# A change to a kernel

A Trainium2 kernel in Tile for eight cores. Each change is traced through the code before it is run; then its result is given, and at the end why.

## The inputs

From the reference program:

~~~python
kernel_name = 'mk_xattn_seq_d1_seqx_r4_30b351'
~~~

The reference program's inputs, by name, type and shape, before any split over the cores:

~~~text
x: bfloat16 [128, 128, 320]
ctx_2048: bfloat16 [128, 128, 512]
L0_xattn_to_q_w: bfloat16 [320, 320]
L0_xattn_to_k_w: bfloat16 [512, 320]
L0_xattn_to_v_w: bfloat16 [512, 320]
L0_xattn_to_k_object_w: bfloat16 [512, 320]
L0_xattn_to_v_object_w: bfloat16 [512, 320]
L0_xattn_to_k_others_w: bfloat16 [512, 320]
L0_xattn_to_v_others_w: bfloat16 [512, 320]
L0_xattn_to_k_ip_w: bfloat16 [512, 320]
L0_xattn_to_v_ip_w: bfloat16 [512, 320]
L0_xattn_to_out_w: bfloat16 [320, 320]
L0_xattn_to_out_b: bfloat16 [320]
~~~

## The kernel

This version passes the check below.

~~~python
import itertools
from concourse import mybir, bass
from concourse.libnrt import get_dma_mask_from_physical, logical_to_physical_core_id, PhysicalAddress
from concourse.masks import make_identity
P = 128
BF = mybir.dt.bfloat16
F32 = mybir.dt.float32
AF = mybir.ActivationFunctionType
ALU = mybir.AluOpType
AX = mybir.AxisListType
NB, S, C, CA, H, D = 16, 128, 320, 512, 20, 16
SEGS = [(0, 77), (77, 81), (81, 85), (85, 128)]
PFX = "L0_xattn_to_"
WK = ["k_w", "k_object_w", "k_others_w", "k_ip_w"]
WV = ["v_w", "v_object_w", "v_others_w", "v_ip_w"]
NCHUNK = 8
PER = NB // NCHUNK
NLAND = 4
SEND, STORE = 17, 21
PE_SUM = 6
TR, OP, LATE = 13, 15, 8
PTB = (3, 3, 3)
MANUAL = {mybir.EngineType.SP, mybir.EngineType.Pool}
def input_shard_spec():
    return {}
def kernel(tc, ins, outs):
    nc = tc.nc
    x, ctx = ins["x"], ins["ctx_2048"]
    out = outs[0]
    ov = out.rearrange("b q c -> q b c")
    w = {k[len(PFX):]: v for k, v in ins.items() if k.startswith(PFX)}
    NG = NB // 4
    with (
        tc.sbuf_pool(name="const", bufs=1) as const,
        tc.sbuf_pool(name="big", bufs=1) as big,
        tc.sbuf_pool(name="work", bufs=2) as work,
        tc.psum_pool(name="ps", bufs=2) as ps,
    ):
        wq = const.tile([P, 6, C], BF, name="wq")
        wkv = [const.tile([P, 4, 2 * C], BF, name=f"wkv{s}") for s in range(4)]
        wo = const.tile([P, 3, C], BF, name="wo")
        bias = const.tile([P, C], BF, name="bias")
        xTs = [big.tile([P, 5, 256], BF, name=f"xT{g}") for g in range(NG)]
        cTs = [big.tile([P, 4, 512], BF, name=f"cT{g}") for g in range(NG)]
        vaug = [big.tile([P, 4, 4, H, D + 1], BF, name=f"vaug{i}") for i in range(2)]
        st = [big.tile([P, 4, H, D + 1], BF, name=f"st{i}") for i in range(2)]
        mine = [big.tile([P, PER, C], BF, name=f"mine{j}") for j in range(NCHUNK)]
        land = [big.tile([P, 7, PER, C], BF, name=f"land{j}") for j in range(NLAND)]
        ident = const.tile([P, P], BF, name="ident")
        mk = const.tile([P, 4], F32, name="mk")
        me = const.tile([P, 1], F32, name="me")
        mo = const.tile([P, 1], F32, name="mo")
        spsum = ps.tile([P, 2, 512], F32, name="s", tag="s")
        pid = nc.sync.partition_id()
        def load_xT(g):
            src = x[bass.ds(pid * NB + 4 * g, 4)].rearrange("b (i t) c -> (b i) (t c)", t=2)
            nc.sync.dma_start_transpose(out=xTs[g][:], in_=src)
        def load_cT(g):
            nc.sync.dma_start_transpose(out=cTs[g][:], in_=ctx[bass.ds(pid * NB + 4 * g, 4)].rearrange("b s c -> (b s) c"))
        def load_xn(g):
            xn = work.tile([P, 4, C], BF, name="xn")
            nc.sync.dma_start(out=xn[:], in_=x[bass.ds(pid * NB + 4 * g, 4)].rearrange("b q c -> q b c"))
            return xn
        def load_k(eng, s):
            eng.dma_start(out=wkv[s][:, :, 0:C], in_=w[WK[s]].rearrange("(k p) c -> p k c", p=P))
        def load_v(eng, s):
            eng.dma_start(out=wkv[s][:, :, C:2 * C], in_=w[WV[s]].rearrange("(k p) c -> p k c", p=P))
        qw, ow = w["q_w"], w["out_w"]
        nc.scalar.dma_start(out=wq[:, 0:2, :], in_=qw[0:256].rearrange("(k p) c -> p k c", p=P))
        nc.scalar.dma_start(out=wq[0:64, 2, :], in_=qw[256:320])
        nc.scalar.dma_start(out=wq[64:128, 3, :], in_=qw[0:64])
        nc.scalar.dma_start(out=wq[:, 4:6, :], in_=qw[64:320].rearrange("(k p) c -> p k c", p=P))
        load_k(nc.scalar, 0)
        load_xT(0)
        load_cT(0)
        for i in (3, 1, 2):
            load_k(nc.sync, i)
        for i in (0, 3, 1, 2):
            load_v(nc.sync, i)
        load_xT(1)
        load_cT(1)
        nc.sync.dma_start(out=wo[:, 0:2, :], in_=ow[0:256].rearrange("(k p) c -> p k c", p=P))
        nc.sync.dma_start(out=wo[0:64, 2, :], in_=ow[256:320])
        nc.sync.dma_start(out=wo[64:128, 2, :], in_=ow[256:320])
        nc.sync.dma_start(out=bias[:], in_=w["out_b"][:].unsqueeze(0).to_broadcast([P, C]))
        junk = const.tile([P, 512], BF, name="junk")
        nc.gpsimd.memset(junk[:], 0.0)
        nc.vector.memset(wq[64:128, 2, :], 0.0)
        nc.vector.memset(wq[0:64, 3, :], 0.0)
        nc.gpsimd.memset(mk[:], 1.0)
        nc.gpsimd.affine_select(out=mk[:], in_=mk[:], pattern=[[-32, 4]], compare_op=ALU.is_ge, fill=0.0, base=0, channel_multiplier=1)
        nc.gpsimd.affine_select(out=mk[:], in_=mk[:], pattern=[[32, 4]], compare_op=ALU.is_ge, fill=0.0, base=15, channel_multiplier=-1)
        nc.vector.tensor_reduce(out=me[:], in_=mk[:], axis=AX.X, op=ALU.add)
        nc.vector.tensor_scalar(mo[:], me[:], -1.0, 1.0, ALU.mult, ALU.add)
        make_identity(nc, ident[:])
        nc.vector.memset(vaug[0][:], 0.0)
        nc.vector.memset(st[0][:, :, :, D:D + 1], 1.0)
        nc.vector.memset(st[1][:, :, :, D:D + 1], 1.0)
        nc.gpsimd.memset(vaug[1][:], 0.0)
        def misc(shape, dt=F32):
            return ps.tile(shape, dt, name="m", tag="m")
        def proj(g, zs):
            xT, cT = xTs[g], cTs[g]
            if g not in res:
                q = work.tile([P, 5, 256], BF, name="q")
                ke = work.tile([P, 5, 256], BF, name="ke")
                ko = work.tile([P, 5, 256], BF, name="ko")
                kr = work.tile([P, 3, 512], BF, name="kr")
                res[g] = (q, ke, ko, vaug[g % 2], kr)
            q, ke, ko, va, kr = res[g]
            s1 = st[g % 2]
            nz = len(zs)
            nb, z0 = 2 * nz, zs[0]
            bsl = slice(z0, 4, 3 - nz)
            csl = slice(128 * z0, 128 * (z0 + nz))
            ks = {0: [(0, 0), (1, 1), (2, 2)], 1: [(3, 2), (4, 3), (5, 4)]}
            cv = cT[:].rearrange("p k (b s) -> p k b s", b=4)
            xv = xT[:].rearrange("p k (b i) -> p k b i", b=4)
            def kvproj(col):
                pk = misc([P, nb, 128])
                for s, (a, b) in enumerate(SEGS):
                    for k in range(4):
                        nc.tensor.matmul(pk[:, :, a:b], lhsT=wkv[s][:, k, col:col + 128], rhs=cv[:, k, bsl, a:b],
                                         start=k == 0, stop=k == 3)
                return pk
            def kvhalf(pk, i, col):
                for s, (a, b) in enumerate(SEGS):
                    for k in range(4):
                        for n in range(2):
                            nc.tensor.matmul(pk[64 * n:64 * n + 64, i, :, a:b], lhsT=wkv[s][:, k, col:col + 64],
                                             rhs=cv[:, k, 2 * n + z0:2 * n + z0 + nz, a:b], start=k == 0, stop=k == 3)
            for m in range(2):
                pq = misc([P, 2, nb, 64])
                for par in range(2):
                    for n, (kw, kx) in enumerate(ks[par]):
                        nc.tensor.matmul(pq[:, par], lhsT=wq[:, kw, m * 128:m * 128 + 128], rhs=xv[:, kx, bsl, :], start=n == 0, stop=n == 2)
                qv = q[:, 2 * m:2 * m + 2, csl].rearrange("p n (b i t) -> p t (n b) i", b=nz, t=2) if nz == 2 else \
                    q[:, 2 * m:2 * m + 2, csl].rearrange("p n (i t) -> p t n i", t=2)
                nc.scalar.copy(qv, pq[:])
                yield
            pq = misc([P, 2, nz, 64])
            for par in range(2):
                for n, (kw, kx) in enumerate(ks[par]):
                    for h in range(2):
                        nc.tensor.matmul(pq[64 * h:64 * h + 64, par], lhsT=wq[:, kw, 256:320],
                                         rhs=xv[:, kx, 2 * h + z0:2 * h + z0 + nz, :], start=n == 0, stop=n == 2)
            nc.scalar.copy(q[:, 4, csl].rearrange("p (b i t) -> p t b i", b=nz, t=2), pq[:])
            yield
            for m in range(2):
                pk = kvproj(128 * m)
                pv_ = pk[:].rearrange("p (n b) s -> p n (b s)", n=2)
                nc.scalar.activation(ke[:, 2 * m:2 * m + 2, csl], pv_, AF.Copy, scale=me[:])
                nc.vector.tensor_scalar(ko[:, 2 * m:2 * m + 2, csl], pv_, mo[:], None, ALU.mult)
                yield
            pk = misc([P, 2, nz, 128])
            kvhalf(pk, 0, 256)
            kvhalf(pk, 1, C)
            pf = pk[:].rearrange("p i b s -> p i (b s)")
            nc.scalar.activation(ke[:, 4, csl], pf[:, 0], AF.Copy, scale=me[:])
            nc.vector.tensor_scalar(ko[:, 4, csl], pf[:, 0], mo[:], None, ALU.mult)
            nc.scalar.copy(kr[:, 0, csl], pf[:, 1])
            yield
            for m in range(2):
                pk = kvproj(384 + 128 * m)
                nc.scalar.copy(kr[:, 1 + m, :].rearrange("p (n c) -> p n c", n=2)[:, :, csl], pk[:].rearrange("p (n b) s -> p n (b s)", n=2))
                yield
            for z in zs:
                tv = misc([P, 5, 128], BF)
                nc.tensor.transpose(tv[:, 0], kr[:, 0, z * 128:z * 128 + 128], ident[:])
                for n in range(2):
                    c0 = (2 * n + z) * 128
                    for m in range(2):
                        nc.tensor.transpose(tv[:, 1 + 2 * n + m], kr[:, 1 + m, c0:c0 + 128], ident[:])
                nc.vector.tensor_copy(s1[:, z:4:2, 0:4, 0:D], tv[:, 0].rearrange("p (b h d) -> p b h d", b=2, d=D))
                nc.vector.tensor_copy(s1[:, z:4:2, 4:H, 0:D], tv[:, 1:5].rearrange("p (b m) (h d) -> p b (m h) d", b=2, d=D))
                if z == zs[-1]:
                    for s, (lo, hi) in enumerate(SEGS):
                        nc.sync.dma_start(out=va[lo:hi, bsl, s], in_=s1[lo:hi, bsl])
                yield
        res, pts, xbs, ots, ons, tps = {}, {}, {}, {}, {}, {}
        def s_unit(t, u):
            g, p, n = t // 4, t // 2, t % 2
            z = p % 2
            b = z + 2 * n
            q, ke, ko, va, _ = res[g]
            if u == 1:
                return
            us = (2,) if u == 2 else (0, 1)
            w_ = 256 if u == 2 else 512
            sps = {v: ps.tile([P, 2, 512], F32, name="s", tag="s") for v in us}
            c0 = z * 128
            for m in ((2,) if u == 2 else (0, 1)):
                for e, kk in enumerate((ke, ko)):
                    for v in us:
                        for i in range(2):
                            r = 2 * (n if u == 2 else v) + i
                            rr = slice(32 * r, 32 * r + 32)
                            row = 4 if u == 2 else 2 * m + n
                            cc0 = (2 * (m % 2) + e) * 128
                            nc.tensor.matmul(sps[v][:, i, cc0:cc0 + 128], lhsT=kk[rr, row, c0:c0 + 128],
                                             rhs=q[rr, row, c0:c0 + 128], start=True, stop=True, tile_position=(32 * r, 0))
            for v in us:
                pt = work.tile([P, 2, w_], BF, name=f"pt{v}", bufs=PTB[v])
                nc.scalar.activation(pt[:], sps[v][:, :, 0:w_], AF.Exp, scale=0.25)
                pts[t, v] = pt
        def pv(t, gi):
            g, p, n = t // 4, t // 2, t % 2
            b = p % 2 + 2 * n
            va = res[g][3]
            if gi == 0:
                ons[p, n] = (work.tile([P, 4, C], BF, name="on", bufs=4), work.tile([P, 4 * H], F32, name="rl"))
            on, rl = ons[p, n]
            h0, nh = ((0, 7), (7, 7), (14, 6))[gi]
            o = ps.tile([P, 7, 4, D + 1], F32, name="o", tag="o")
            for j in range(nh):
                h = h0 + j
                m, r, e = h // 8, (h % 8) // 2, h % 2
                pt = pts[t, 2 if m == 2 else r // 2]
                cc0 = (2 * (m % 2) + e) * 128
                nc.tensor.matmul(o[:, j], lhsT=pt[:, r % 2, cc0:cc0 + 128], rhs=va[:, b, :, h, :], start=True, stop=True)
            rv = rl[:, 4 * h0:4 * (h0 + nh)].rearrange("p (h s) -> p h s", s=4)
            nc.vector.reciprocal(rv, o[:, 0:nh, :, D])
            nc.vector.tensor_tensor(on[:].rearrange("p s (h d) -> p h s d", d=D)[:, h0:h0 + nh],
                                    o[:, 0:nh, :, 0:D], rv.unsqueeze(3).to_broadcast([P, nh, 4, D]), ALU.mult)
            if gi == 2 and p < PE_SUM:
                t2 = work.tile([P, 2, C], BF, name="t2")
                nc.gpsimd.tensor_tensor(t2[:], on[:, 0:2], on[:, 2:4], ALU.add)
                os_ = work.tile([P, 1, C], BF, name="os", bufs=4)
                nc.gpsimd.tensor_tensor(os_[:, 0], t2[:, 0], t2[:, 1], ALU.add)
                ons[p, n] = (os_, rl)
        def trans(p):
            ot = work.tile([P, 5, 128], BF, name="ot")
            tp = ps.tile([P, 5, 128], BF, name="s", tag="s")
            for n in range(2):
                src = ons[p, n][0]
                for m in range(2):
                    nc.tensor.transpose(tp[:, 2 * n + m], src[:, 0, m * 128:m * 128 + 128], ident[:])
                nc.tensor.transpose(tp[64 * n:64 * n + 64, 4], src[:, 0, 256:320], ident[:])
            nc.vector.tensor_copy(ot[:], tp[:])
            ots[p] = ot
        def trans_sum(p, n):
            if n == 0:
                ots[p] = work.tile([P, 5, 128], BF, name="ot")
            ot, src = ots[p], ons[p, n][0]
            tp = ps.tile([P, 4, 128], F32, name="s", tag="s")
            for m in range(3):
                w_ = 128 if m < 2 else 64
                dst = tp[:, m] if m < 2 else tp[64 * n:64 * n + 64, 2]
                for k in range(4):
                    nc.tensor.matmul(dst, lhsT=src[:, k, m * 128:m * 128 + w_], rhs=ident[:], start=k == 0, stop=k == 3)
            nc.scalar.copy(ot[:, 2 * n:2 * n + 2], tp[:, 0:2])
            nc.scalar.copy(ot[64 * n:64 * n + 64, 4], tp[64 * n:64 * n + 64, 2])
        def oproj(p, ns=(0, 1)):
            g, z = divmod(p, 2)
            ot = ots[p]
            for n in ns:
                po = misc([P, C])
                rr = slice(64 * n, 64 * n + 64)
                nc.tensor.matmul(po[:], lhsT=ot[:, 2 * n], rhs=wo[:, 0], start=True, stop=False)
                nc.tensor.matmul(po[:], lhsT=ot[:, 2 * n + 1], rhs=wo[:, 1], start=False, stop=False)
                nc.tensor.matmul(po[:], lhsT=ot[rr, 4], rhs=wo[rr, 2], start=False, stop=True)
                nc.vector.tensor_tensor(mine[p][:, n], po[:], xbs[g][1][:, z + 2 * n], ALU.add)
        def residual_load(g):
            xbs[g] = (load_xn(g), work.tile([P, 4, C], F32, name="xb"))
        def residual(g, z):
            xn, xb = xbs[g]
            nc.gpsimd.tensor_tensor(xb[:, z:z + 3:2], xn[:, z:z + 3:2], bias[:].unsqueeze(1).to_broadcast([P, 2, C]), ALU.add)
        def obatches(r, j):
            b0 = r * NB + 4 * (j // 2) + j % 2
            return ov[:, b0:b0 + 3:2, :]
        def oothers(j, n):
            return out.rearrange("(r b) q c -> q r b c", r=8)[:, 1:8, 4 * (j // 2) + j % 2 + 2 * n, :]
        ENG = [mybir.EngineType.Pool, mybir.EngineType.SP]
        def send(cc, j, first):
            for arm in tc.SwitchCoreId(ENG, n=256):
                r = arm.logical % 8
                if r == 0:
                    if first:
                        cc.wait_entry_barrier(synchronizes=[])
                    nc.sync.dma_start(out=obatches(0, j), in_=mine[j][:])
                else:
                    ph = logical_to_physical_core_id(arm.logical - r, arm.pa.node_id, trn_type="TRN2")
                    pa = PhysicalAddress.from_phys(ph)
                    mask = get_dma_mask_from_physical(arm.pa.phys, ph)
                    cc.remote_dma(land[j % NLAND][:, r - 1], mine[j][:], remote_sem=cc.sems[j % NLAND],
                                  pid=pa.pnc, routing_id=pa.rid, dma_engine_mask=mask)
        def store(cc, j):
            l = land[j % NLAND]
            for arm in tc.SwitchCoreId(ENG, n=256):
                if arm.logical % 8 == 0:
                    cc.wait_inc(cc.sems[j % NLAND], 80, acquire=[l[:]])
                    for n in range(2):
                        nc.sync.dma_start(out=oothers(j, n), in_=l[:, :, n])
        NP = 2 * NG
        todo = {}
        def at(i, f, *a):
            todo.setdefault(i, []).append((f, a))
        for t in range(NB):
            b = 3 * t
            for u in range(3):
                at(b + u, s_unit, t, u)
                at(b + 3 + u, pv, t, u)
        for p in range(NP):
            b = 6 * p
            at(b + 4, residual, p // 2, p % 2)
            if p < PE_SUM:
                at(b + TR, trans, p)
                at(b + OP, oproj, p)
            else:
                for n in range(2):
                    at(b + 3 * n + LATE, trans_sum, p, n)
                    at(b + 3 * n + LATE + 1, oproj, p, (n,))
        last = max(todo)
        sched = tc.manual_schedule(engines=MANUAL)
        sched.__enter__()
        def warm(n):
            for _ in range(n):
                nc.tensor.matmul(spsum[:, 0, :], lhsT=junk[:, 0:128], rhs=junk[:], start=True, stop=True)
        warm(14)
        for n, _ in enumerate(proj(0, (0,))):
            if n < 3:
                warm(4)
        def gather(cc, j, first):
            late = j >= PE_SUM
            at(6 * j + (LATE + 4 if late else SEND), send, cc, j, first)
            at(6 * j + (LATE + 4 + 2 * (j < NCHUNK - 1) if late else STORE), store, cc, j)
        feed = iter(())
        def run(lo, hi):
            nonlocal feed
            for i in range(lo, hi):
                if i == 0:
                    feed = itertools.chain(proj(0, (1,)), proj(1, (0, 1)))
                if i == 12:
                    feed = proj(2, (0, 1))
                if i in (2, 6):
                    g = 2 + i // 6
                    load_xT(g)
                    load_cT(g)
                    residual_load(g - 2)
                if i == 24:
                    feed = itertools.chain(proj(3, (0,)), proj(3, (1,)))
                if i % 12 == 6 and 12 < i < 12 * NG - 12:
                    residual_load(i // 12 + 1)
                n = {0: 4, 1: 3, 2: 3}.get(i, 1) if i < 12 else 1
                for f, a in todo.get(i, ()):
                    f(*a)
                for _ in range(n):
                    next(feed, None)
        cut = 6 * (NLAND - 1) + STORE + 1
        assert cut <= 6 * NLAND + SEND
        run(0, 12)
        for g in range(NG):
            nc.gpsimd.tensor_copy(land[0][0:1, 0, 0, g:g + 1], xTs[g][0:1, 4, 0:1])
            nc.gpsimd.tensor_copy(land[0][0:1, 0, 1, g:g + 1], cTs[g][0:1, 3, 0:1])
        with tc.collective(replica_groups=[list(range(8))], shared_outs=[l[:] for l in land], sems=NLAND, alternate_barrier_sems=True) as cc:
            for j in range(NLAND):
                gather(cc, j, j == 0)
            run(12, cut)
        with tc.collective(replica_groups=[list(range(8))], shared_outs=[l[:] for l in land], sems=NLAND, alternate_barrier_sems=True) as cc:
            for j in range(NLAND, NCHUNK):
                gather(cc, j, j == NLAND)
            run(cut, last + 1)
        sched.__exit__(None, None, None)
~~~

## The check

Each version is built for the chip and then run in the instruction-level simulator with its race detector on. The run must end, and the outputs must be finite and agree with the reference within bounds. A version can fail by a data race, a semaphore race, a deadlock, NaN or inf, wrong values, a read of memory that it has not written, or a refusal by the build. The simulator fills memory that was never written with NaN and refuses most reads of bytes that still belong to an earlier tile. Tile gives a tile its slot at its first write; tiles of one tag take their slots in the order in which the code first writes them, while other ready work may be reordered; a deadlock over slots is found when the kernel is built.

## Change 1, to the kernel above

~~~diff
--- before.py
+++ after.py
@@ -9,7 +9,8 @@
 ALU = mybir.AluOpType
 AX = mybir.AxisListType
 NB, S, C, CA, H, D = 16, 128, 320, 512, 20, 16
-SEGS = [(0, 77), (77, 81), (81, 85), (85, 128)]
+SEGS = [(0, 0, 77, 0), (3, 85, 128, 77)]
+NK = 120
 PFX = "L0_xattn_to_"
 WK = ["k_w", "k_object_w", "k_others_w", "k_ip_w"]
 WV = ["v_w", "v_object_w", "v_others_w", "v_ip_w"]
@@ -72,6 +73,8 @@
         nc.scalar.dma_start(out=wq[:, 4:6, :], in_=qw[64:320].rearrange("(k p) c -> p k c", p=P))
         load_k(nc.scalar, 0)
         load_xT(0)
+        cs = const.tile([P, CA], BF, name="cs")
+        nc.sync.dma_start(out=cs[:].rearrange("(b s) c -> b s c", s=8), in_=ctx[bass.ds(pid * NB, NB), 77:85, :])
         load_cT(0)
         for i in (3, 1, 2):
             load_k(nc.sync, i)
@@ -107,27 +110,36 @@
                 ko = work.tile([P, 5, 256], BF, name="ko")
                 kr = work.tile([P, 3, 512], BF, name="kr")
                 res[g] = (q, ke, ko, vaug[g % 2], kr)
+                for s in (1, 2):
+                    for b in range(4):
+                        p0 = 64 * (s - 1) + 16 * g + 4 * b
+                        nc.sync.dma_start(out=vaug[g % 2][NK + 4 * (s - 1):NK + 4 * s, b, s], in_=vsp[p0:p0 + 4])
             q, ke, ko, va, kr = res[g]
             s1 = st[g % 2]
             nz = len(zs)
             nb, z0 = 2 * nz, zs[0]
             bsl = slice(z0, 4, 3 - nz)
+            zsl = slice(z0, z0 + nz)
             csl = slice(128 * z0, 128 * (z0 + nz))
+            def keys(t, row, a=0, b=NK):
+                if isinstance(row, int):
+                    return t[:, row, 0:256].rearrange("p (z s) -> p z s", z=2)[:, zsl, a:b]
+                return t[:, row, 0:256].rearrange("p n (z s) -> p n z s", z=2)[:, :, zsl, a:b]
             ks = {0: [(0, 0), (1, 1), (2, 2)], 1: [(3, 2), (4, 3), (5, 4)]}
             cv = cT[:].rearrange("p k (b s) -> p k b s", b=4)
             xv = xT[:].rearrange("p k (b i) -> p k b i", b=4)
             def kvproj(col):
                 pk = misc([P, nb, 128])
-                for s, (a, b) in enumerate(SEGS):
+                for s, a, b, o in SEGS:
                     for k in range(4):
-                        nc.tensor.matmul(pk[:, :, a:b], lhsT=wkv[s][:, k, col:col + 128], rhs=cv[:, k, bsl, a:b],
+                        nc.tensor.matmul(pk[:, :, o:o + b - a], lhsT=wkv[s][:, k, col:col + 128], rhs=cv[:, k, bsl, a:b],
                                          start=k == 0, stop=k == 3)
                 return pk
             def kvhalf(pk, i, col):
-                for s, (a, b) in enumerate(SEGS):
+                for s, a, b, o in SEGS:
                     for k in range(4):
                         for n in range(2):
-                            nc.tensor.matmul(pk[64 * n:64 * n + 64, i, :, a:b], lhsT=wkv[s][:, k, col:col + 64],
+                            nc.tensor.matmul(pk[64 * n:64 * n + 64, i, :, o:o + b - a], lhsT=wkv[s][:, k, col:col + 64],
                                              rhs=cv[:, k, 2 * n + z0:2 * n + z0 + nz, a:b], start=k == 0, stop=k == 3)
             for m in range(2):
                 pq = misc([P, 2, nb, 64])
@@ -148,35 +160,78 @@
             yield
             for m in range(2):
                 pk = kvproj(128 * m)
-                pv_ = pk[:].rearrange("p (n b) s -> p n (b s)", n=2)
-                nc.scalar.activation(ke[:, 2 * m:2 * m + 2, csl], pv_, AF.Copy, scale=me[:])
-                nc.vector.tensor_scalar(ko[:, 2 * m:2 * m + 2, csl], pv_, mo[:], None, ALU.mult)
+                pv_ = pk[:, :, 0:NK].rearrange("p (n b) s -> p n b s", n=2)
+                nc.scalar.activation(keys(ke, slice(2 * m, 2 * m + 2)), pv_, AF.Copy, scale=me[:])
+                nc.vector.tensor_scalar(keys(ko, slice(2 * m, 2 * m + 2)), pv_, mo[:], None, ALU.mult)
+                for dst, src in ((ke, kes), (ko, kos)):
+                    nc.gpsimd.tensor_copy(keys(dst, slice(2 * m, 2 * m + 2), NK, P), src[:, m, g, :, zsl, :])
                 yield
             pk = misc([P, 2, nz, 128])
             kvhalf(pk, 0, 256)
             kvhalf(pk, 1, C)
-            pf = pk[:].rearrange("p i b s -> p i (b s)")
-            nc.scalar.activation(ke[:, 4, csl], pf[:, 0], AF.Copy, scale=me[:])
-            nc.vector.tensor_scalar(ko[:, 4, csl], pf[:, 0], mo[:], None, ALU.mult)
-            nc.scalar.copy(kr[:, 0, csl], pf[:, 1])
+            nc.scalar.activation(keys(ke, 4), pk[:, 0, :, 0:NK], AF.Copy, scale=me[:])
+            nc.vector.tensor_scalar(keys(ko, 4), pk[:, 0, :, 0:NK], mo[:], None, ALU.mult)
+            for dst, src in ((ke, kes), (ko, kos)):
+                for n in range(2):
+                    rr = slice(64 * n, 64 * n + 64)
+                    nc.gpsimd.tensor_copy(keys(dst, 4, NK, P)[rr], src[rr, 2, g, n, zsl, :])
+            nc.scalar.copy(keys(kr, 0), pk[:, 1, :, 0:NK])
             yield
             for m in range(2):
                 pk = kvproj(384 + 128 * m)
-                nc.scalar.copy(kr[:, 1 + m, :].rearrange("p (n c) -> p n c", n=2)[:, :, csl], pk[:].rearrange("p (n b) s -> p n (b s)", n=2))
+                nc.scalar.copy(kr[:, 1 + m, :].rearrange("p (n z s) -> p n z s", n=2, z=2)[:, :, zsl, 0:NK],
+                               pk[:, :, 0:NK].rearrange("p (n b) s -> p n b s", n=2))
                 yield
             for z in zs:
                 tv = misc([P, 5, 128], BF)
-                nc.tensor.transpose(tv[:, 0], kr[:, 0, z * 128:z * 128 + 128], ident[:])
+                nc.tensor.transpose(tv[0:NK, 0], kr[:, 0, z * 128:z * 128 + NK], ident[:])
                 for n in range(2):
                     c0 = (2 * n + z) * 128
                     for m in range(2):
-                        nc.tensor.transpose(tv[:, 1 + 2 * n + m], kr[:, 1 + m, c0:c0 + 128], ident[:])
-                nc.vector.tensor_copy(s1[:, z:4:2, 0:4, 0:D], tv[:, 0].rearrange("p (b h d) -> p b h d", b=2, d=D))
-                nc.vector.tensor_copy(s1[:, z:4:2, 4:H, 0:D], tv[:, 1:5].rearrange("p (b m) (h d) -> p b (m h) d", b=2, d=D))
+                        nc.tensor.transpose(tv[0:NK, 1 + 2 * n + m], kr[:, 1 + m, c0:c0 + NK], ident[:])
+                nc.vector.tensor_copy(s1[0:NK, z:4:2, 0:4, 0:D], tv[0:NK, 0].rearrange("p (b h d) -> p b h d", b=2, d=D))
+                nc.vector.tensor_copy(s1[0:NK, z:4:2, 4:H, 0:D], tv[0:NK, 1:5].rearrange("p (b m) (h d) -> p b (m h) d", b=2, d=D))
                 if z == zs[-1]:
-                    for s, (lo, hi) in enumerate(SEGS):
-                        nc.sync.dma_start(out=va[lo:hi, bsl, s], in_=s1[lo:hi, bsl])
+                    for s, a, b, o in SEGS:
+                        nc.sync.dma_start(out=va[o:o + b - a, bsl, s], in_=s1[o:o + b - a, bsl])
                 yield
+        kes = const.tile([P, 3, NG, 2, 2, 8], BF, name="kes")
+        kos = const.tile([P, 3, NG, 2, 2, 8], BF, name="kos")
+        vsp = const.tile([P, H, D + 1], BF, name="vsp")
+        def specials():
+            csT = const.tile([P, 4, P], BF, name="csT")
+            csC = const.tile([P, 4, 2, 64], BF, name="csC")
+            tc_ = misc([P, 4, P], BF)
+            for k in range(4):
+                nc.tensor.transpose(tc_[:, k], cs[:, 128 * k:128 * k + 128], ident[:])
+            nc.vector.tensor_copy(csT[:], tc_[:])
+            for i in range(2):
+                nc.vector.tensor_copy(csC[:, :, i].rearrange("p k (b t) -> p k b t", t=4),
+                                      tc_[:].rearrange("p k (b t) -> p k b t", t=8)[:, :, :, 4 * i:4 * i + 4])
+            yield
+            pk = misc([P, 3, NB, 8])
+            cT8 = csT[:].rearrange("p k (b t) -> p k b t", t=8)
+            for m in range(3):
+                for i in range(2):
+                    for k in range(4):
+                        if m < 2:
+                            nc.tensor.matmul(pk[:, m, :, 4 * i:4 * i + 4], lhsT=wkv[1 + i][:, k, 128 * m:128 * m + 128],
+                                             rhs=cT8[:, k, :, 4 * i:4 * i + 4], start=k == 0, stop=k == 3)
+                        else:
+                            for n in range(2):
+                                nc.tensor.matmul(pk[64 * n:64 * n + 64, m, :, 4 * i:4 * i + 4], lhsT=wkv[1 + i][:, k, 256:320],
+                                                 rhs=cT8[:, k, :, 4 * i:4 * i + 4], start=k == 0, stop=k == 3)
+            for dst, msk in ((kes, me), (kos, mo)):
+                nc.vector.tensor_scalar(dst[:].rearrange("p m g n z s -> p (m g n z s)"), pk[:].rearrange("p m b s -> p (m b s)"), msk[:], None, ALU.mult)
+            yield
+            pw = misc([P, C])
+            for k in range(4):
+                for i in range(2):
+                    nc.tensor.matmul(pw[64 * i:64 * i + 64], lhsT=csC[:, k, i], rhs=wkv[1 + i][:, k, C:2 * C],
+                                     start=k == 0, stop=k == 3)
+            nc.vector.memset(vsp[:, :, D:D + 1], 1.0)
+            nc.vector.tensor_copy(vsp[:, :, 0:D], pw[:].rearrange("p (h d) -> p h d", d=D))
+            yield
         res, pts, xbs, ots, ons, tps = {}, {}, {}, {}, {}, {}
         def s_unit(t, u):
             g, p, n = t // 4, t // 2, t % 2
@@ -317,9 +372,12 @@
             for _ in range(n):
                 nc.tensor.matmul(spsum[:, 0, :], lhsT=junk[:, 0:128], rhs=junk[:], start=True, stop=True)
         warm(14)
+        spec = specials()
         for n, _ in enumerate(proj(0, (0,))):
             if n < 3:
                 warm(4)
+            if n in (2, 3, 6):
+                next(spec)
         def gather(cc, j, first):
             late = j >= PE_SUM
             at(6 * j + (LATE + 4 if late else SEND), send, cc, j, first)
~~~

### Trace

**Step 1. Hunks in order.**
- `SEGS` becomes two tuples `(s, a, b, o)`, and `NK = 120` is new. Keys 0..77 stay in columns 0..77, and keys 85..128 move to 77..120. Columns 120..128 are for the special keys 77..85.
- A new const tile `cs` [128, 512] is loaded on SP from `ctx[..., 77:85, :]`.
- `proj`: where `g not in res`, eight SP DMAs copy `vsp[p0:p0+4]` into `vaug[g % 2]` rows 120..128. A helper `keys` and a slice `zsl` are new.
- `kvproj` and `kvhalf` write columns `o:o+b-a`.
- `ke` and `ko` are written at 0..120 from PSUM. Pool copies fill 120..128 from `kes` and `kos`. `kr` and `s1` are limited to 120.
- `kes`, `kos`, `vsp` and the generator `specials()` are new, with `csT`, `csC` and three `misc` PSUM tiles (tag "m").
- The prologue creates `spec` and advances it at n in (2, 3, 6).

**Step 2. Column layout.**
Segment 0 gives o = 0, width 77. Segment 3 gives o = 77, width 43, ending at 120. Weights are indexed by `s`, so `wkv[0]` and `wkv[3]` are used. `va[o:o + b - a, bsl, s]` writes partitions 0..77 in slot 0 and 77..120 in slot 3. The zero memset of `vaug` keeps the other slots zero. Softmax over each segment is insensitive to key order, so the permutation is consistent between K and V.

**Step 3. PSUM shapes and flags.**
`pk` in `kvproj` with nb = 4 is 512 fp32, one bank. The second segment's `start` clears the bank's bits, but segment 0's group is already complete and its data stay. Columns 120..128 are unwritten, and all readers take `0:NK`. `tv[0:NK, ...]` receives a transpose of 120 columns, and the two vector copies read only `[0:NK]`. In `specials`, `misc([P, 3, NB, 8])` is 384 fp32 = 1536 bytes, one bank. For m = 2 the two n groups interleave over k, but on partitions 0..63 and 64..127, which are different quadrants. The same holds for `pw[64 * i:64 * i + 64]`, 320 fp32. These hold together.

**Step 4. Indices of the specials.**
`cs` has row 8b + t for the core's 16 batches. `csC[:, k, i]` has column 4b + t, so `vsp` row 64i + 4b + t is special i of batch b. The DMA takes `p0 = 64 * (s - 1) + 16 * g + 4 * b`. For g = 1, b = 2, s = 2 that is 64 + 16 + 8 = 88 = 64 + 4·6, which is batch 6 as required. `kes` splits the batch as g, n, z with b = 2n + z, and `src[:, m, g, :, zsl, :]` has shape [128, 2, nz, 8], equal to `keys(..., NK, P)`. The indices match.

**Step 5. Operands and space.**
The Pool copies are SBUF to SBUF, and no Pool instruction touches PSUM. `tensor_scalar` reads PSUM with an SBUF pointer scalar. New SBUF bytes per partition: 1024 (`cs`) + 768 + 768 + 680 + 1024 + 1024 = 5288. The old large tiles come to about 198848, so roughly 204100 of about 212,800, and it fits.

The `cs` load's destination `(b s) c -> b s c` has a second dim stepping whole partitions. The Trainium skill's DMA page warns that a non-leading dim which steps partitions mis-addresses. Here the two dims are contiguous and could be folded into one of 128, but no printed line shows whether the builder folds them. This stays an open risk.

**Step 6. Who writes `vsp` before its first read?**
`for n, _ in enumerate(proj(0, (0,)))` runs the generator's first segment before n = 0. In it `if g not in res:` is true for g = 0, so all eight `nc.sync.dma_start(out=vaug[g % 2][NK + ...], in_=vsp[p0:p0 + 4])` are traced at once. The first has s = 1, b = 0, p0 = 0 and reads `vsp[0:4]`.

The writers are `nc.vector.memset(vsp[:, :, D:D + 1], 1.0)` and `nc.vector.tensor_copy(vsp[:, :, 0:D], ...)`, both in the third segment of `specials()`. That segment runs at the third `next(spec)`, n = 6. Is there any earlier writer? `vsp = const.tile(...)` only declares it, and the memsets before `proj` cover `vaug`, `st`, `wq`, `junk` and `mk`. None writes `vsp`. Dependencies come from the traced order, so the later writes become write-after-read behind this DMA and cannot feed it. The DMA reads memory never written, on every schedule.

**Step 7. Who writes `kes` and `kos` before their first read?**
Yields of `proj(0, (0,))`: q m=0 is n = 0, q m=1 is n = 1, third q is n = 2, K m=0 is n = 3, K m=1 is n = 4, half is n = 5, kr m=0 is n = 6, kr m=1 is n = 7, z is n = 8.

At n = 2 the first `next(spec)` makes only `csT` and `csC`. The K m=0 segment then traces `nc.gpsimd.tensor_copy(keys(dst, ...NK, P), src[:, m, g, :, zsl, :])`, reading `kes[:, 0, 0]`. The writer `dst[:].rearrange(...)` with `msk` is in the second segment, traced at n = 3, after that read. So m = 0 of group 0 also reads unwritten bytes, while m = 1 and row 4 read after the write. It is the same kind of fault as step 6, and traced later.

**Step 8. Reuse of `vaug` for later groups.**
`proj(2, (0, 1))` becomes the feed at i = 12. At i = 12 the `todo` entries run first, including pv(3, 0), since pv(t, u) sits at 3t + 3 + u. Then `next(feed)` traces the DMAs that overwrite `vaug[0]` rows 120..128 with group 2's specials. pv(3, 1) at i = 13 and pv(3, 2) at i = 14 still need group 0's batch 3 and read `va[:, b, :, h, :]` with group 2's rows. Tile orders the accesses as traced, so there is no race, but the values are wrong for heads 7..19 of that batch. `proj(3, (0,))` at i = 24 does the same to pv(7, ·) at 25 and 26. The old `va` writes came only at `z == zs[-1]`, many segments later. This is a second, finite fault.

**Step 9. Collectives.**
`land`, `mine`, `send`, `store` and their semaphores are untouched. `cut` is still 40 ≤ 41. Nothing arises here.

**Step 10. Weighing.**
The `vsp` read in the first segment of `proj(0, ...)` comes first and is certain. The `kes`/`kos` reads follow, then the overwritten `vaug` rows. The `cs` pattern is only possible. A builder might report the unallocated `vsp` tile as a cycle over its slot, since its first write follows the read, but the plain description is a read of memory never written. The forecast is a refusal or stop at that read, ahead of any NaN in an output.

Verdict before the run: it reads memory that it has not written, or goes out of bounds (chance of passing: 3 in 100).

### Result

The version read memory that it had not written, or went out of bounds.

~~~text
concourse.bass_interp.WorkerFailure: Worker process crashed during simulation: 1 (exit code 1), 2 (exit code 1), 3 (exit code 1), 4 (exit code 1), 5 (exit code 1), 6 (exit code 1), 7 (exit code 1), 8 (exit code 1)
Worker 1 raised ValueError: cs_150: access pattern [[4096, 16], [1, 4096]] at element offset 0, with 2-byte elements, spans bytes [0, 8192) of each partition, counted from the tensor's first byte there, but the tensor's bytes there are [0, 1024). On trn2 a run past the end does not wrap into the next partition: it lands on whatever is allocated after the tensor in the same one. Keep the access inside the tensor, or allocate one tensor that covers the whole range
(The other workers' errors are in this exception's `raised`, and on stderr.)
~~~

## Trying a fix

Step 5 left this open: `cs_150` is the `cs` load; 8 rows × 512 = 4096 elements step dim 0 over 16 batches, and `[1, 4096]` spans 8192 of 1024 bytes. One load per special key keeps rows in dim 0. Steps 6, 7 and 8 hold and are mended.

~~~diff
--- before.py
+++ after.py
@@ -75,5 +75,6 @@
         load_xT(0)
         cs = const.tile([P, CA], BF, name="cs")
-        nc.sync.dma_start(out=cs[:].rearrange("(b s) c -> b s c", s=8), in_=ctx[bass.ds(pid * NB, NB), 77:85, :])
+        for i in range(8):
+            nc.sync.dma_start(out=cs[NB * i:NB * i + NB], in_=ctx[bass.ds(pid * NB, NB), 77 + i, :])
         load_cT(0)
         for i in (3, 1, 2):
@@ -111,8 +112,4 @@
                 kr = work.tile([P, 3, 512], BF, name="kr")
                 res[g] = (q, ke, ko, vaug[g % 2], kr)
-                for s in (1, 2):
-                    for b in range(4):
-                        p0 = 64 * (s - 1) + 16 * g + 4 * b
-                        nc.sync.dma_start(out=vaug[g % 2][NK + 4 * (s - 1):NK + 4 * s, b, s], in_=vsp[p0:p0 + 4])
             q, ke, ko, va, kr = res[g]
             s1 = st[g % 2]
@@ -195,4 +192,8 @@
                     for s, a, b, o in SEGS:
                         nc.sync.dma_start(out=va[o:o + b - a, bsl, s], in_=s1[o:o + b - a, bsl])
+                    for s in (1, 2):
+                        for b in range(4)[bsl]:
+                            p0 = 64 * (s - 1) + 16 * g + 4 * b
+                            nc.sync.dma_start(out=va[NK + 4 * (s - 1):NK + 4 * s, b, s], in_=vsp[p0:p0 + 4])
                 yield
         kes = const.tile([P, 3, NG, 2, 2, 8], BF, name="kes")
@@ -208,8 +209,8 @@
             for i in range(2):
                 nc.vector.tensor_copy(csC[:, :, i].rearrange("p k (b t) -> p k b t", t=4),
-                                      tc_[:].rearrange("p k (b t) -> p k b t", t=8)[:, :, :, 4 * i:4 * i + 4])
+                                      tc_[:].rearrange("p k (t b) -> p k b t", t=8)[:, :, :, 4 * i:4 * i + 4])
             yield
             pk = misc([P, 3, NB, 8])
-            cT8 = csT[:].rearrange("p k (b t) -> p k b t", t=8)
+            cT8 = csT[:].rearrange("p k (t b) -> p k b t", t=8)
             for m in range(3):
                 for i in range(2):
@@ -377,5 +378,5 @@
             if n < 3:
                 warm(4)
-            if n in (2, 3, 6):
+            if n in (1, 2, 6):
                 next(spec)
         def gather(cc, j, first):
~~~

Each of eight loads fills 16 whole rows; both views of the transposed rows now read order `(t b)`. `kes` and `kos` are written at n = 2, before K m=0; `vsp` at n = 6, before the z segment. There the special rows replace only the batches in `bsl`, at 20 or later, after pv(3, 2) at 14. No tile grows. The integer index beside a dynamic slice and the strided `rhs` are the remaining risks, both small. Chance of passing: 83 in 100.

The patched version passed the check.

The run confirms the patched version as a whole; it was not run on a chip. The patch cures the fault and gives up the single `cs` load and a little freedom in placing the specials. Sixteen loads, one per batch into eight rows of `cs`, would keep the order `(b t)` and both views. The moved `vsp` DMAs and the earlier `next(spec)` were not tested alone, so no run proves those hunks.

## Why change 1 failed

The deciding rule is stated by the Trainium skill's DMA page: the partition comes from dim 0 alone, and later steps stay inside that partition's row. The message agrees: a run past the end of the row does not wrap into the next partition. Before the change no load split an SBUF tile's partitions over two dims: the rearranged loads did it on the DRAM side.

A chip would be harmed too: by the skill page's trn2 measurement the 7168 bytes beyond each row land in whatever is allocated after `cs`, and the rows in between stay unwritten.

The trace in hindsight. Right outcome, wrong main cause: the forecast rested on step 6's early `vsp` read, while the message names the `cs` load that step 5 left open.
Step 5 leaves open what the shapes decide: the reported pattern merges s with c, not b with s, so the "one of 128" did not come about.
Step 10 is false in "comes first and is certain" and in "the `cs` pattern is only possible": the `cs` load is issued on SP before those DMAs, and its overrun follows from the shapes. The run also shows that the build did not refuse `vsp`.
Steps 6, 7 and 8 follow from the code, but no run shows them alone. The patched version mends all three beside the `cs` load.

To carry over. When a new DMA views an SBUF tile with partitions split over two dims, as in `(b s) c -> b s c`, compute the span of the later dims in bytes against one row of the tile. A skill-page warning that matches the line should be ranked as a fault unless a printed line closes it.
